# Single-precision "replicated" (float32r) operands and a wider row for the matmuls that sum messages over repeated source nodes

A Trainium2 kernel in raw Bass, reviewed for correctness before it was run.

## The reference

~~~python
import numpy as np
import jax
import jax.numpy as jnp
def _softmax(x, axis=-1):
    return jax.nn.softmax(x, axis=axis)
def _gelu(x):
    return jax.nn.gelu(x, approximate=True)
def _silu(x):
    return jax.nn.silu(x)
def _sigmoid(x):
    return jax.nn.sigmoid(x)
def _layernorm(x, axis=-1, eps=1e-05):
    m = jnp.mean(x, axis=axis, keepdims=True)
    v = jnp.var(x, axis=axis, keepdims=True)
    return (x - m) / jnp.sqrt(v + eps)
def _scatter_add(tgt, idx, src, axis=0):
    return tgt.at[idx].add(src)
def _segment_sum(src, seg, n):
    return jax.ops.segment_sum(src, seg, n)
kernel_name = 'mk_gnn_resnorm_d1_gnn_r8_ed59f7'
def setup_inputs(seed: int=0):
    np.random.seed(seed)
    _w = jnp.asarray
    def _rec_inputs():
        import jax
        import jax.numpy as jnp
        _gk = jax.random.key(seed)
        x = -0.0006008 + 1.001 * jax.random.normal(jax.random.fold_in(_gk, 1), (6250, 128), jnp.float32)
        src = jax.random.randint(jax.random.fold_in(_gk, 2), (200000,), 0, 6250, jnp.int32)
        dst = jnp.minimum((6250 * jax.random.uniform(jax.random.fold_in(_gk, 3), (200000,)) ** 2.0).astype(jnp.int32), 49999)
        _o = jnp.argsort(dst, stable=True)
        src = src[_o]
        dst = dst[_o]
        edge_attr_20 = jax.random.uniform(jax.random.fold_in(_gk, 12), (200000, 20), jnp.float32, 0.0, 1)
        edge_weight = jax.random.uniform(jax.random.fold_in(_gk, 13), (200000,), jnp.float32, 0.0, 0.999998)
        return (x, src, dst, edge_attr_20, edge_weight)
    x, src, dst, edge_attr_20, edge_weight = _rec_inputs()
    def _L0_gnn_setup():
        import jax, jax.numpy as jnp
        import numpy as np
        N_ATOMS = 2500
        N_EDGES = 80000
        N_BASIS = 128
        N_RBF = 20
        N_FILT = 128
        def ssp(v):
            return jax.nn.softplus(v) - jnp.log(2.0).astype(v.dtype)
        key = jax.random.key(seed)
        ks = jax.random.split(key, 16)
        s = lambda fan_in: 1.0 / np.sqrt(fan_in)
        return {'x': jax.random.normal(ks[0], (N_ATOMS, N_BASIS), dtype=jnp.float32), 'f_ij': jax.random.uniform(ks[1], (N_EDGES, N_RBF), dtype=jnp.float32), 'rcut_ij': jax.random.uniform(ks[2], (N_EDGES,), dtype=jnp.float32), 'idx_i': jax.random.randint(ks[3], (N_EDGES,), 0, N_ATOMS), 'idx_j': jax.random.randint(ks[4], (N_EDGES,), 0, N_ATOMS), 'W_in2f': jax.random.normal(ks[5], (N_BASIS, N_FILT), dtype=jnp.float32) * s(N_BASIS), 'W_filt1': jax.random.normal(ks[6], (N_RBF, N_FILT), dtype=jnp.float32) * s(N_RBF), 'b_filt1': jnp.zeros((N_FILT,), dtype=jnp.float32), 'W_filt2': jax.random.normal(ks[7], (N_FILT, N_FILT), dtype=jnp.float32) * s(N_FILT), 'b_filt2': jnp.zeros((N_FILT,), dtype=jnp.float32), 'W_out1': jax.random.normal(ks[8], (N_FILT, N_BASIS), dtype=jnp.float32) * s(N_FILT), 'b_out1': jnp.zeros((N_BASIS,), dtype=jnp.float32), 'W_out2': jax.random.normal(ks[9], (N_BASIS, N_BASIS), dtype=jnp.float32) * s(N_BASIS), 'b_out2': jnp.zeros((N_BASIS,), dtype=jnp.float32)}
    _L0_gnn_all = _L0_gnn_setup()
    _L0_gnn_in = {k: v for k, v in _L0_gnn_all.items() if k in ('W_in2f', 'W_filt1', 'b_filt1', 'W_filt2', 'b_filt2', 'W_out1', 'b_out1', 'W_out2', 'b_out2')}
    del _L0_gnn_all
    return {'x': x, 'src': src, 'dst': dst, 'edge_attr_20': edge_attr_20, 'edge_weight': edge_weight, 'L0_gnn_W_in2f': _L0_gnn_in['W_in2f'], 'L0_gnn_W_filt1': _L0_gnn_in['W_filt1'], 'L0_gnn_b_filt1': _L0_gnn_in['b_filt1'], 'L0_gnn_W_filt2': _L0_gnn_in['W_filt2'], 'L0_gnn_b_filt2': _L0_gnn_in['b_filt2'], 'L0_gnn_W_out1': _L0_gnn_in['W_out1'], 'L0_gnn_b_out1': _L0_gnn_in['b_out1'], 'L0_gnn_W_out2': _L0_gnn_in['W_out2'], 'L0_gnn_b_out2': _L0_gnn_in['b_out2']}
def reference(x, src, dst, edge_attr_20, edge_weight, L0_gnn_W_in2f, L0_gnn_W_filt1, L0_gnn_b_filt1, L0_gnn_W_filt2, L0_gnn_b_filt2, L0_gnn_W_out1, L0_gnn_b_out1, L0_gnn_W_out2, L0_gnn_b_out2):
    import jax
    import jax.numpy as jnp
    def _L0_gnn_ref(x, f_ij, rcut_ij, idx_i, idx_j, W_in2f, W_filt1, b_filt1, W_filt2, b_filt2, W_out1, b_out1, W_out2, b_out2):
        import jax, jax.numpy as jnp
        import numpy as np
        N_ATOMS = 2500
        N_EDGES = 80000
        N_BASIS = 128
        N_RBF = 20
        N_FILT = 128
        def ssp(v):
            return jax.nn.softplus(v) - jnp.log(2.0).astype(v.dtype)
        n_atoms = x.shape[0]
        h = x @ W_in2f
        Wij = ssp(f_ij @ W_filt1 + b_filt1) @ W_filt2 + b_filt2
        Wij = Wij * rcut_ij[:, None]
        x_ij = h[idx_j] * Wij
        agg = jax.ops.segment_sum(x_ij, idx_i, num_segments=n_atoms)
        out = ssp(agg @ W_out1 + b_out1) @ W_out2 + b_out2
        return out
    x = _layernorm(x + _L0_gnn_ref(x, edge_attr_20, edge_weight, src, dst, L0_gnn_W_in2f, L0_gnn_W_filt1, L0_gnn_b_filt1, L0_gnn_W_filt2, L0_gnn_b_filt2, L0_gnn_W_out1, L0_gnn_b_out1, L0_gnn_W_out2, L0_gnn_b_out2), axis=-1)
    return x
_drawn_inputs = setup_inputs
def setup_inputs(seed=0):
    import zlib
    import numpy as np
    out = dict(_drawn_inputs(seed))
    spreads = {'L0_gnn_b_filt1': (0.0, 0.1),
     'L0_gnn_b_filt2': (0.0, 0.1),
     'L0_gnn_b_out1': (0.0, 0.1),
     'L0_gnn_b_out2': (0.0, 0.1)}
    factors = {}
    for name, (base, spread) in spreads.items():
        noise = np.random.default_rng([zlib.crc32(name.encode()), seed]).standard_normal(out[name].shape)
        drawn = base * np.exp(spread * noise) if base else spread * noise
        out[name] = jnp.asarray(drawn.astype(out[name].dtype))
    for name, factor in factors.items():
        out[name] = (out[name] * factor).astype(out[name].dtype)
    return out
~~~

## The kernel before

This version passed the check below.

Parts that the change does not touch are left out, as marked.

~~~python
import math
from contextlib import ExitStack
import concourse.bass as bass
import numpy as np
from concourse import mybir
from concourse.alu_op_type import AluOpType as ALU
P = 128
NODES, DIM, RBF = 6250, 128, 20
EDGES = 200000
TILES = 4
GROUP = TILES * P
GROUPS = -(-EDGES // GROUP)
QUAD = 4
UNIT = 24
ROUTED_AT = (3, 6, 10, 13, 17, 20, 23)
PER_UNIT = len(ROUTED_AT)
FIRST_ROUTED = 3
ROUTE_PLAN = {3: {(1, 2): (0,), (1, 3): (1,), (2, 0): (2,), (2, 1): (3,), (2, 2): (4, 5), (2, 3): (6,)},
              4: {(2, 0): (0,), (2, 2): (1, 2), (2, 3): (3,), (3, 0): (4,), (3, 2): (5,), (3, 3): (6,)}}
UNITS = -(-GROUPS // UNIT)
SLOTS = UNITS * UNIT
QUADS = SLOTS // QUAD
EDGES_PAD = SLOTS * GROUP
REAL_TILES = -(-EDGES // P)
PEELED = 2
LOOPS = UNITS - 1 - PEELED
LAST_UNIT = (UNITS - 1) * UNIT
HALF = UNIT // 2
ROUTES = PER_UNIT * (UNITS - 1)
TABLES = 4
PER_QUAD = QUAD * TILES
PAIRS = (GROUPS + 1) // 2
STRIPS = 2
STRIP = P // STRIPS
SLOT_TILES = 7
BUCKETS = STRIPS * SLOT_TILES
BUCKET = 448
SLOT_ROWS = SLOT_TILES * P
MOVING = 3 * DIM + 2
RING = SLOT_TILES
ROW = DIM + 1
CHUNK = 4 * P
FULL_CHUNKS = NODES // CHUNK
NODE_ROWS = -(-NODES // P) * P
TABLE_ROWS = NODE_ROWS + P
WINDOW_ROWS = TABLE_ROWS
LAST_H = WINDOW_ROWS - FULL_CHUNKS * CHUNK
LAST_OUT = NODE_ROWS - FULL_CHUNKS * CHUNK
PAD_SRC = NODES
WINDOW_NODES = P // 3
ROUND = 1.5 * 2.0 ** 23
BAND = 32
WEIGHT_COL = HALF * TILES
WINDOW_COL = 2 * HALF * TILES
SLOT_COL = WINDOW_COL + HALF
COLS = SLOT_COL + 4 * TILES
LN2 = math.log(2.0)
EXP_ARG_MAX = 41.0
EPS = 1e-5
META_HOTS, META_STEPS = 20, 49
CONSTS = 10
BIAS_ROWS = 96
CHUNKS = FULL_CHUNKS + 1
CHUNK_FILL = 4
CHUNK_PAIRS = (FULL_CHUNKS - 2 - CHUNK_FILL) // 2
FIFTHS = 5
ZEROED = 16 * FIFTHS * TABLES
assert LAST_OUT == P and LAST_H == 2 * P and RBF < BAND and QUAD * BAND == P
assert TABLE_ROWS % (FIFTHS * P) == 0 and FULL_CHUNKS // 2 - 1 == FIFTHS
assert BUCKETS * BUCKET == NODE_ROWS > NODES and RING == PER_UNIT == SLOT_TILES and UNIT % 4 == 0 and HALF % 4 == 0
assert LAST_UNIT < GROUPS <= LAST_UNIT + 7
F32, BF16 = mybir.dt.float32, mybir.dt.bfloat16
I32, U16 = mybir.dt.int32, mybir.dt.uint16
ACT = mybir.ActivationFunctionType
AX_X = mybir.AxisListType.X
def number(g):
    return UNIT * g[0] + g[1]
def plus(g, n):
    return g[0], g[1] + n
def routed(i):
    return 0 <= i < LAST_UNIT and i % UNIT in ROUTED_AT
def plain(i):
    return i >= 0 and not routed(i)
def every(i):
    return i >= 0
def through(g, kind=every):
    return sum(map(kind, range(UNIT))) * g[0] + sum(map(kind, range(g[1] + 1)))
def last_before(g, kind, n=0):
    for i in range(g[1] - 1, -1, -1):
        if kind(i) and (n == 0 or (g[1] - i) % n == 0):
            return g[0], i
    return None
def exists(g):
    return not isinstance(g[0], int) or 0 <= g[1] < GROUPS
def is_at(g, n):
    return isinstance(g[0], int) and g[1] == n
def pair_of(g):
    return g[0], g[1] // 2
def through_pair(pair):
    return UNIT // 2 * pair[0] + (pair[1] + 1)
def quad_landed(quad):
    return 16 * (UNIT // QUAD // 2) * quad[0] + 16 * (quad[1] // 2 + 1)
def quad_number(quad):
    return UNIT // QUAD * quad[0] + quad[1]
def through_half(g):
    return 2 * g[0] + g[1] // HALF + 1
def table_adds(k, adds):
    return (adds - k + TABLES - 1) // TABLES
def unit_adds(g, kind, tile):
    return TILES * sum(kind(i) for i in range(g[1] // UNIT * UNIT, g[1])) + tile
def table_of(g, kind, tile):
    return unit_adds(g, kind, tile) % TABLES
def adds_before(g, kind, tile, k):
    per_unit = table_adds(k, TILES * sum(map(kind, range(UNIT))))
    return 16 * per_unit * g[0] + 16 * (g[1] // UNIT * per_unit + table_adds(k, unit_adds(g, kind, tile)))
def tiles_in(g):
    if isinstance(g[0], int):
        return max(0, min(TILES, REAL_TILES - g[1] * TILES))
    return TILES
def interval(g):
    i = g[1]
    if i < 0:
        return (g[0], 0), -1, 0
    if i >= LAST_UNIT:
        return (g[0], ROUTES), i - LAST_UNIT, 4
    m = sum(map(routed, range(i)))
    start = max([k for k in range(i) if routed(k)], default=-1) + 1
    return (g[0], m), i - start, min(k for k in range(i, i + UNIT) if routed(k)) - start + 1
def tiles_routed(g, place):
    m, j, groups = interval(g)
    if j < 0 or not routes(plus(m, -1)):
        return ()
    return ROUTE_PLAN[groups].get((j, place), ())
def group_of(r):
    return r[0], r[1] // PER_UNIT * UNIT + ROUTED_AT[r[1] % PER_UNIT]
def exists_pair(pair):
    return not isinstance(pair[0], int) or 0 <= pair[1] < PAIRS
def routes(r):
    return not isinstance(r[0], int) or 0 <= r[1] < ROUTES
def through_routed(r):
    return PER_UNIT * r[0] + (r[1] + 1)
def through_tile(r, k):
    return SLOT_TILES * PER_UNIT * r[0] + (SLOT_TILES * r[1] + k + 1)
def routed_for(m):
    return [r for r in range(m[1] - RING - 1, m[1] - 1) if routes((m[0], r))]
def left_over(e):
    return range(max(m for m in range(ROUTES + 1) if m % SLOT_TILES == e) - 1, ROUTES)
def taken(m, x):
    if isinstance(m[0], int) and m[1] > ROUTES:
        rest = left_over(m[1] - ROUTES - 1)
        return (m[0], rest[x]) if x < len(rest) else None
    r = plus(m, x - RING - 1)
    return r if routes(r) else None
def slot_tile(m):
    return m[1] - ROUTES - 1 if isinstance(m[0], int) and m[1] > ROUTES else m[1] % SLOT_TILES
def through_taken(m, x):
    before = sum(taken((0, n), y) is not None for n in range(m[1]) for y in range(RING))
    return RING * PER_UNIT * m[0] + (before + sum(taken((0, m[1]), y) is not None for y in range(x + 1)))
def first_taken(m):
    return min([x for x in range(RING) if taken(m, x) is not None], default=None)
def last_taken(m):
    return max([x for x in range(RING) if taken(m, x) is not None], default=None)
def through_adds(m, strip):
    return STRIPS * PER_UNIT * m[0] + (STRIPS * (m[1] - 2) + strip + 1)
def chunk_number(c):
    return 2 * c[0] + c[1]
def after_chunk(c):
    return 2 * c[0] + (c[1] + 1)
def landed_chunk(c):
    return 16 * c[0] + 16 * (c[1] // 2 + 1)
def is_chunk(c):
    return not isinstance(c[0], int) or 0 <= c[1] < CHUNKS
def is_last(c):
    return isinstance(c[0], int) and c[1] == CHUNKS - 1
def tiles_of(c):
    return LAST_OUT // P if is_last(c) else CHUNK // P
def build(nc, t):
    with ExitStack() as ctx:
        def sb(name, shape, dt):
            return ctx.enter_context(nc.sbuf_tensor(name, shape, dt))
        def sem(name):
            return ctx.enter_context(nc.semaphore(name))
        def dram(name, shape, dt):
            return nc.dram_tensor(name, shape, dt, kind="Internal").ap()
        dst16 = dram("dst16", (EDGES_PAD,), U16)
        src16 = dram("src16", (EDGES_PAD,), U16)
        base_d = dram("window_base", (SLOTS,), F32)
        spread_d = dram("window_spread", (SLOTS,), F32)
        h_parts = dram("h_parts", (WINDOW_ROWS, 3 * DIM), BF16)
        tables = [dram(f"table{k}", (TABLE_ROWS, DIM), F32) for k in range(TABLES)]
        arena = -(-nc.sbuf_base // 32) * 32
        sb("arena", [P, (70784 + 8 * TABLES * CHUNK) // 4 + 8], F32)
        def at(offset, name, shape, dt):
            return nc.alloc_sbuf_tensor_at(name, shape, dt, offset=arena + offset)
        ident = sb("ident", [P, P], F32)
        row_id = sb("row_id", [P, 1], F32)
        row_third = sb("row_third", [P, 1], F32)
        row_up = sb("row_up", [P, 1], F32)
        row_node = sb("row_node", [P, 1], F32)
        spare_row = sb("spare_row", [P, 1], F32)
        order_bits = sb("order_bits", [P, 1], I32)
        order_twice = sb("order_twice", [P, 1], F32)
        minus_ln2 = sb("minus_ln2", [P, P], F32)
        ones_bias = sb("ones_bias", [P, P], BF16)
        w_in = sb("w_in", [P, DIM], F32)
        w_f1 = sb("w_f1", [P, DIM], F32)
        w_f2 = sb("w_f2", [P, DIM], F32)
        w_o1 = sb("w_o1", [P, DIM], F32)
        w_o2 = sb("w_o2", [P, DIM], F32)
        b_o1 = sb("b_o1", [P, 1], F32)
        b_f2 = sb("b_f2", [P, DIM], F32)
        b_o2 = sb("b_o2", [P, DIM], F32)
        bias_f = sb("bias_f", [BIAS_ROWS, TILES, DIM], BF16)
        bias_o = sb("bias_o", [BIAS_ROWS, TILES, DIM], BF16)
        edge_cols = sb("edge_cols", [P, 2 * UNITS, COLS], F32)
        dst_low = sb("dst_low", [QUADS, QUAD], F32)
        dst_high = sb("dst_high", [QUADS, QUAD], F32)
        dst_spread = sb("dst_spread", [QUADS, QUAD], F32)
        base_row = sb("base_row", [1, SLOTS], I32)
        widest = sb("widest", [1, 1], F32)
        narrow = sb("narrow", [1, 1], I32)
        f_t = sb("f_t", [P, 2, GROUP], F32)
        dst_b = sb("dst_b", [P, QUAD, GROUP], U16)
        src_b = sb("src_b", [P, QUAD, TILES, P], U16)
        window = sb("window", [P, QUAD, DIM], BF16)
        cols = sb("cols", [P, 2, COLS], F32)
        pick = sb("pick", [P, 2, GROUP], BF16)
        same = sb("same", [P, 3, TILES, P], F32)
        message = sb("message", [P, 3, TILES, ROW], F32)
        total = sb("total", [P, QUAD, TILES, ROW], F32)
        moved = sb("moved", [P, QUAD, TILES], F32)
        index = sb("index", [P, QUAD, TILES], I32)
        dst_i = sb("dst_i", [P, 2, PER_QUAD], I32)
        x_rows_at = -(-nc.sbuf_base // 32) * 32
        sb("x_rows_space", [P, NODE_ROWS // P * DIM + 8], F32)
        x_rows = nc.alloc_sbuf_tensor_at("x_rows", [P, NODE_ROWS // P * DIM], F32, offset=x_rows_at)
        stats = sb("stats", [P, 2, 4, 6], F32)
        mean_var = sb("mean_var", [P, 2, 4, 2], F32)
        ln_var = sb("ln_var", [P, 2, 4], F32)
        inv_dev = sb("inv_dev", [P, 2, 4], F32)
        eps_col = sb("eps_col", [P, 1], F32)
        acc_t = sb("acc_t", [P, NODE_ROWS], F32)
        node_iota = sb("node_iota", [P, SLOT_ROWS], U16)
        earlier = sb("earlier", [P, P], BF16)
        ones_col = sb("ones_col", [P, 1], F32)
        rank_max = sb("rank_max", [P, 1], F32)
        crowded = sb("crowded", [P, 1], F32)
        crowd = sb("crowd", [1, 1], F32)
        local_parts = sb("local_parts", [P, ROUTES, TILES, 2], BF16)
        slot_node = sb("slot_node", [P, RING, SLOT_TILES], F32)
        src_i = at(0, "src_i", [P, SLOTS * TILES], I32)
        weight_c = at(6528, "weight_c", [P, SLOTS * TILES], F32)
        dst_g = at(13056, "dst_g", [QUADS, QUAD, GROUP], I32)
        src_g = at(21248, "src_g", [QUADS, QUAD, GROUP], I32)
        dst_g16 = at(29440, "dst_g16", [QUADS, QUAD * GROUP], U16)
        src_g16 = at(33536, "src_g16", [QUADS, QUAD * GROUP], U16)
        x_t = at(37632, "x_t", [P, 2, CHUNK], F32)
        h_out = at(41728, "h_out", [P, 2, 4, 3, DIM], BF16)
        h_rest = at(47872, "h_rest", [P, 2, 4, DIM], F32)
        bucket = at(51968, "bucket", [P, ROUTES * TILES], F32)
        local = at(53760, "local", [P, ROUTES * TILES], F32)
        src_r = at(55552, "src_r", [P, ROUTES * TILES], I32)
        in_bucket = at(58496, "in_bucket", [P, BUCKETS, ROUTES * TILES], BF16)
        rank = at(71040, "rank", [P, ROUTES * TILES], F32)
        rank_part = at(72832, "rank_part", [P, ROUTES * TILES], F32)
        bias_tmp = at(74880, "bias_tmp", [P, 2, 3, DIM], F32)
        bias_hi = at(77952, "bias_hi", [P, 2, 3, DIM], BF16)
        base_all = at(79488, "base_all", [P, SLOTS], F32)
        spread_row = at(81120, "spread_row", [1, SLOTS], F32)
        ring = at(0, "ring", [P, RING, SLOT_TILES, MOVING], BF16)
        scat_hot = at(37856, "scat_hot", [P, RING, BUCKET], BF16)
        route_hot = at(44128, "route_hot", [P, TILES, SLOT_ROWS], BF16)
        moving = at(51296, "moving", [P, TILES, MOVING], BF16)
        message_r = at(54400, "message_r", [P, TILES, DIM], F32)
        rest_r = at(56448, "rest_r", [P, TILES, DIM], F32)
        h_rows = at(0, "h_rows", [P, 2, TILES, 3, DIM], BF16)
        h_sum = at(6144, "h_sum", [P, 2, GROUP], F32)
        h_dst = at(70784, "h_dst", [P, 2, GROUP], F32)
        hidden = at(58496, "hidden", [P, QUAD, GROUP], F32)
        soft = at(66688, "soft", [P, 2, GROUP], F32)
        out_rows = at(0, "out_rows", [P, 2, CHUNK], F32)
        half_sum = at(44128, "half_sum", [P, 2, CHUNK], F32)
        agg_t = at(48224, "agg_t", [P, 2, CHUNK], F32)
        y_rows = at(52320, "y_rows", [P, 2, CHUNK], F32)
        parts = at(70784, "parts", [P, 2, TABLES, CHUNK], F32)
        zeros = nc.alloc_sbuf_tensor_at("zeros", [P, TABLE_ROWS // (FIFTHS * P) * DIM], F32, offset=x_rows_at)
        pre_psum = ctx.enter_context(nc.psum_tensor("pre_psum", [P, 2, GROUP], F32))
        both_psum = ctx.enter_context(nc.psum_tensor("both_psum", [P, 2, GROUP], F32))
        unit_psum = ctx.enter_context(nc.psum_tensor("unit_psum", [P, 2, GROUP], F32))
        total_psum = ctx.enter_context(nc.psum_tensor("total_psum", [P, 2, GROUP], F32))
        dst_loaded, src_loaded = sem("dst_loaded"), sem("src_loaded")
        src_cols_loaded, cols_loaded, consts_loaded = sem("src_cols_loaded"), sem("cols_loaded"), sem("consts_loaded")
        src_routed_loaded = sem("src_routed_loaded")
        zeros_made, tables_zeroed = sem("zeros_made"), sem("tables_zeroed")
        const_step, consts_made = sem("const_step"), sem("consts_made")
        dst16_made, src16_made, edges16_stored = sem("dst16_made"), sem("src16_made"), sem("edges16_stored")
        spans_made, spans_stored, spans_loaded = sem("spans_made"), sem("spans_stored"), sem("spans_loaded")
        dve_step = sem("dve_step")
        cols_made, window_cols_made, flag_made = sem("cols_made"), sem("window_cols_made"), sem("flag_made")
        order_made = sem("order_made")
        bias_mm, bias_made = sem("bias_mm"), sem("bias_made")
        x_t_loaded = [sem(f"x_t_loaded{b}") for b in range(2)]
        h_mm, h_hi, h_left, h_mid, h_lo = (sem(n) for n in ("h_mm", "h_hi", "h_left", "h_mid", "h_lo"))
        h_stored = [sem(f"h_stored{b}") for b in range(2)]
        f_loaded = [sem(f"f_loaded{b}") for b in range(2)]
        dst_b_loaded = [sem(f"dst_b_loaded{i}") for i in range(QUAD)]
        src_b_loaded = [sem(f"src_b_loaded{i}") for i in range(QUAD)]
        dst_i_loaded = [sem(f"dst_i_loaded{b}") for b in range(2)]
        window_loaded = [sem(f"window_loaded{i}") for i in range(QUAD)]
        pre_done, abs_done, exp_done = sem("pre_done"), sem("abs_done"), sem("exp_done")
        soft_done, hidden_done, filter_done = sem("soft_done"), sem("hidden_done"), sem("filter_done")
        cols_done, pick_done = sem("cols_done"), sem("pick_done")
        gather_done, h_dst_done = sem("gather_done"), sem("h_dst_done")
        same_done, moved_done, index_done = sem("same_done"), sem("moved_done"), sem("index_done")
        message_done, total_mm_done, total_done = sem("message_done"), sem("total_mm_done"), sem("total_done")
        table_added = [sem(f"table_added{k}") for k in range(TABLES)]
        rows_gathered = [sem(f"rows_gathered{b}") for b in range(2)]
        h_sum_step, pool_turns = sem("h_sum_step"), sem("pool_turns")
        x_rows_loaded = sem("x_rows_loaded")
        parts_loaded = [sem(f"parts_loaded{b}") for b in range(2)]
        e_half, e_agg_t, e_agg_sb = sem("e_half"), sem("e_agg_t"), sem("e_agg_sb")
        e_pre, e_clamp, e_exp, e_ln, e_hidden = (sem(n) for n in ("e_pre", "e_clamp", "e_exp", "e_ln", "e_hidden"))
        e_out, e_row, e_stats, e_aggr = sem("e_out"), sem("e_row"), sem("e_stats"), sem("e_aggr")
        e_ln_var, e_inv, e_norm = sem("e_ln_var"), sem("e_inv"), sem("e_norm")
        out_stored = [sem(f"out_stored{b}") for b in range(2)]
        meta_step, meta_mm, crowd_mm = sem("meta_step"), sem("meta_mm"), sem("crowd_mm")
        acc_zeroed = sem("acc_zeroed")
        hi_done, rest_done, mid_done, lo_done = (sem(n) for n in ("hi_done", "rest_done", "mid_done", "lo_done"))
        local_done, route_hot_done, route_mm_done = sem("local_done"), sem("route_hot_done"), sem("route_mm_done")
# ... lines 330 to 598 left out
        def _(act):
# ... lines 600 to 667 left out
            def copy_total(g, kind):
# ... lines 669 to 672 left out
                act.activation(total[:, g[1] % QUAD, :, :].rearrange("p (a k) d -> p a (k d)", a=2),
                               total_psum[:, :, 0:2 * ROW], ACT.Copy).then_inc(total_done, 1)
            def weigh_h_dst(g, kind):
                if not exists(g):
# ... lines 677 to 854 left out
                copy_total((0, 384), plain)
                split_mid((0, 111))
                soften_abs((0, 194))
                weigh_h_dst((0, 386), plain)
                soften_exp((0, 194))
                copy_total((0, 385), plain)
                soften_ln((0, 194))
                keep_slots((0, 112), 0)
                weigh_h_dst((0, 387), plain)
                keep_slots((0, 112), 1); keep_slots((0, 112), 2)
                copy_total((0, 386), plain)
                soften_abs((0, 195))
                keep_slots((0, 112), 3); keep_slots((0, 112), 4)
                weigh_h_dst((0, 388), plain)
                soften_exp((0, 195))
                keep_slots((0, 112), 5); keep_slots((0, 112), 6)
                copy_total((0, 387), plain)
                soften_ln((0, 195))
                weigh_h_dst((0, 389), plain)
                copy_total((0, 388), plain)
                weigh_h_dst((0, 390), plain)
                copy_total((0, 389), plain); copy_total((0, 390), plain)
            def step_general(g):
                if is_at(g, -2):
                    columns((0, 0), every)
                if g[1] % 2 == 0 and exists(plus(g, 2)):
                    soften_abs(pair_of(plus(g, 2)))
                    soften_exp(pair_of(plus(g, 2)))
                    soften_ln(pair_of(plus(g, 2)))
                if exists(plus(g, -1)):
                    copy_total(plus(g, -1), every)
                if g[1] >= 0 and g[1] % UNIT == 15 and exists(plus(g, UNIT - 15)):
                    columns(plus(g, UNIT - 15), every)
                if g[1] >= 0 and g[1] % UNIT == 3:
                    columns(plus(g, HALF - 3), every)
                if exists(g):
                    weigh_h_dst(g, every)
            with act.If(is_narrow):
                run_units(act, unit, rest)
            with act.Else():
                run_groups(act, step_general)
            def store_rows(c):
                b = c[1] % 2
                act.wait_ge(e_norm, after_chunk(c))
                if is_last(c):
                    full = FULL_CHUNKS * CHUNK
                    act.dma_start(t["out"][full:NODES, :], out_rows[0:NODES - full, b, 0:DIM]
                                  ).then_inc(out_stored[b], 16)
                else:
                    act.dma_start(t["out"][bass.ds(chunk_number(c) * CHUNK, CHUNK), :]
                                  .rearrange("(t p) d -> p t d", t=4),
                                  out_rows[:, b, :].rearrange("p (t d) -> p t d", d=DIM)).then_inc(out_stored[b], 16)
            def last_layers(i):
                if is_chunk(plus(i, -3)):
                    store_rows(plus(i, -3))
                c = plus(i, 1)
                if is_chunk(c):
                    b, n = c[1] % 2, tiles_of(c) * P
                    act.wait_ge(e_agg_t, after_chunk(c))
                    previous(act, e_pre, c, after_chunk)
                    act.activation(agg_t[:, b, 0:n], both_psum[:, b, 0:n], ACT.Copy).then_inc(e_agg_sb, 1)
                c = i
                if is_chunk(c):
                    b, n = c[1] % 2, tiles_of(c) * P
                    act.wait_ge(e_clamp, after_chunk(c))
                    act.activation(soft[:, b, 0:n], soft[:, b, 0:n], ACT.Exp).then_inc(e_exp, 1)
                    act.wait_ge(e_exp, after_chunk(c))
                    act.activation(soft[:, b, 0:n], soft[:, b, 0:n], ACT.Ln, bias=1.0).then_inc(e_ln, 1)
                c = plus(i, -1)
                if is_chunk(c):
                    b, tiles = c[1] % 2, tiles_of(c)
                    act.wait_ge(e_aggr, after_chunk(c))
                    previous(act, e_inv, c, after_chunk)
                    act.activation(ln_var[:, b, 0:tiles], mean_var[:, b, 0:tiles, 1], ACT.Ln, bias=eps_col[:, 0:1]
                                   ).then_inc(e_ln_var, 1)
                    act.wait_ge(e_ln_var, after_chunk(c))
                    previous(act, e_norm, c, after_chunk)
                    act.activation(inv_dev[:, b, 0:tiles], ln_var[:, b, 0:tiles], ACT.Exp, scale=-0.5
                                   ).then_inc(e_inv, 1)
            run_last_layers(act, last_layers)
            for b in range(2):
                act.wait_ge(out_stored[b], landed_chunk((0, CHUNKS - 1 - (CHUNKS - 1 - b) % 2)))
        @block.vector
        def _(dve):
            dve.wait_ge(dst_loaded, 16)
            dve.tensor_reduce(dst_low[:, :], dst_g[:, :, :], AX_X, ALU.min).then_inc(spans_made, 1)
            dve.tensor_reduce(dst_high[:, :], dst_g[:, :, :], AX_X, ALU.max).then_inc(dve_step, 1)
            dve.wait_ge(spans_made, 1)
            dve.wait_ge(dve_step, 1)
            dve.tensor_tensor(dst_spread[:, :], dst_high[:, :], dst_low[:, :], ALU.subtract).then_inc(spans_made, 1)
            dve.tensor_copy(dst_g16[:, :], dst_g[:, :, :].rearrange("p g e -> p (g e)")).then_inc(dst16_made, 1)
            dve.wait_ge(src_loaded, 16)
            dve.tensor_copy(src_g16[:, :], src_g[:, :, :].rearrange("p g e -> p (g e)")).then_inc(src16_made, 1)
            def make_order():
                dve.wait_ge(consts_made, CONSTS)
                dve.tensor_single_scalar(order_bits[:, :], order_bits[:, :], 23, op=ALU.arith_shift_left
                                         ).then_inc(order_made, 1)
                dve.wait_ge(order_made, 1)
                order = order_bits[:, 0:1].bitcast(F32)
                dve.tensor_scalar(order_twice[:, :], order, 2.0, None, ALU.mult).then_inc(order_made, 1)
                dve.tensor_copy(message[:, :, :, DIM:ROW].rearrange("p b k a -> p (b k a)"),
                                order.to_broadcast([P, 3 * TILES])).then_inc(order_made, 1)
                dve.tensor_scalar(row_third[:, :], row_id[:, :], 1.0, 1.0 / 3.0, ALU.subtract, ALU.mult
                                  ).then_inc(order_made, 1)
                dve.wait_ge(order_made, 4)
                dve.tensor_scalar(row_up[:, :], row_third[:, :], ROUND, None, ALU.add).then_inc(order_made, 1)
                dve.wait_ge(order_made, 5)
                dve.tensor_scalar(row_node[:, :], row_up[:, :], ROUND, None, ALU.subtract).then_inc(order_made, 1)
            def make_biases():
                dve.wait_ge(consts_loaded, 16 * 8)
                dve.wait_ge(bias_mm, 1)
                dve.tensor_tensor(bias_tmp[:, 0, 0, :], total_psum[:, 0, 0:DIM], b_f2[:, :], ALU.add
                                  ).then_inc(dve_step, 1)
                dve.tensor_tensor(bias_tmp[:, 1, 0, :], total_psum[:, 0, DIM:2 * DIM], b_o2[:, :], ALU.add
                                  ).then_inc(dve_step, 1)
                steps = 6
                for part in range(3):
                    dve.wait_ge(dve_step, steps)
                    dve.tensor_copy(bias_hi[:, :, part, :], bias_tmp[:, :, part, :]).then_inc(dve_step, 1)
                    steps += 1
                    if part < 2:
                        dve.wait_ge(dve_step, steps)
                        dve.tensor_tensor(bias_tmp[:, :, part + 1, :], bias_tmp[:, :, part, :], bias_hi[:, :, part, :],
                                          ALU.subtract).then_inc(dve_step, 1)
                        steps += 1
                dve.memset(bias_f[:, :, :], 0.0).then_inc(dve_step, 1)
                dve.memset(bias_o[:, :, :], 0.0).then_inc(dve_step, 1)
                dve.wait_ge(dve_step, steps + 2)
                for which, dest in enumerate((bias_f, bias_o)):
                    for part in range(3):
                        q = 32 * part
                        dve.tensor_copy(dest[q:q + 1, :, :], bias_hi[q:q + 1, which:which + 1, part, :]
                                        .to_broadcast([1, TILES, DIM])).then_inc(bias_made, 1)
            def place_routed():
                dve.wait_ge(src_routed_loaded, 16)
                dve.wait_ge(consts_made, CONSTS)
                dve.tensor_scalar(rank_part[:, :], src_r[:, :], 0.5 - BUCKET / 2, 1.0 / BUCKET, ALU.add, ALU.mult
                                  ).then_inc(meta_step, 1)
                dve.wait_ge(meta_step, 1)
                dve.tensor_scalar(rank[:, :], rank_part[:, :], ROUND, None, ALU.add).then_inc(meta_step, 1)
                dve.wait_ge(meta_step, 2)
                dve.tensor_scalar(bucket[:, :], rank[:, :], ROUND, None, ALU.subtract).then_inc(meta_step, 1)
                dve.wait_ge(meta_step, 3)
                for b in range(BUCKETS):
                    dve.tensor_scalar(in_bucket[:, b, :], bucket[:, :], float(b), None, ALU.is_equal
                                      ).then_inc(meta_step, 1)
                dve.scalar_tensor_tensor(local[:, :], bucket[:, :], -float(BUCKET), src_r[:, :], ALU.mult, ALU.add
                                         ).then_inc(meta_step, 1)
                steps = 3 + BUCKETS + 1
                dve.wait_ge(meta_step, steps)
                nodes = local[:, :].rearrange("p (g k) -> p g k", k=TILES)
                dve.tensor_copy(local_parts[:, :, :, 0], nodes).then_inc(meta_step, 1)
                steps += 1
                dve.wait_ge(meta_step, steps)
                dve.tensor_tensor(local_parts[:, :, :, 1], nodes, local_parts[:, :, :, 0], ALU.subtract
                                  ).then_inc(meta_step, 1)
                steps += 1
                assert steps == META_HOTS
                for b in range(BUCKETS):
                    dve.wait_ge(meta_mm, b + 1)
                    part = rank if b == 0 else rank_part
                    dve.wait_ge(meta_step, steps)
                    dve.tensor_tensor(part[:, :], unit_psum[:, b % 2, 0:ROUTES * TILES], in_bucket[:, b, :], ALU.mult
                                      ).then_inc(meta_step, 1)
                    steps += 1
                    if b:
                        dve.wait_ge(meta_step, steps)
                        dve.tensor_tensor(rank[:, :], rank[:, :], rank_part[:, :], ALU.add).then_inc(meta_step, 1)
                        steps += 1
                assert steps == META_STEPS - 2
                dve.wait_ge(meta_step, steps)
                places = (bucket[:, :].rearrange("p (u c) -> p u c", c=PER_UNIT * TILES),
                          rank[:, :].rearrange("p (u c) -> p u c", c=PER_UNIT * TILES))
                slots = edge_cols[:, 0:2 * (UNITS - 1), SLOT_COL:COLS].rearrange("p (u h) c -> p u h c", h=2)
                n = FIRST_ROUTED * TILES
                for half, c, d in ((0, slice(0, n), slice(0, n)), (1, slice(n, PER_UNIT * TILES), slice(0, 4 * TILES))):
                    dve.scalar_tensor_tensor(slots[:, :, half, d], places[0][:, :, c], float(STRIP), places[1][:, :, c],
                                             ALU.mult, ALU.add).then_inc(meta_step, 1)
                dve.memset(slots[:, :, 0, n:4 * TILES], 0.0).then_inc(meta_step, 1)
                dve.memset(edge_cols[:, 2 * (UNITS - 1):2 * UNITS, SLOT_COL:COLS], 0.0).then_inc(meta_step, 1)
                dve.tensor_reduce(rank_max[:, :], rank[:, :], AX_X, ALU.max).then_inc(meta_step, 1)
                dve.wait_ge(meta_step, steps + 5)
                dve.tensor_scalar(crowded[:, :], rank_max[:, :], float(STRIP) - 0.5, None, ALU.is_gt
                                  ).then_inc(meta_step, 1)
            def judge_windows():
                dve.wait_ge(spans_loaded, 32)
                dve.wait_ge(order_made, 6)
                dve.tensor_scalar(edge_cols[:, :, WINDOW_COL:WINDOW_COL + HALF],
                                  base_all[:, :].rearrange("p (h i) -> p h i", i=HALF), row_node[:, 0:1], None, ALU.add
                                  ).then_inc(window_cols_made, 1)
                dve.tensor_scalar(base_row[:, :], base_all[0:1, :], 3.0, None, ALU.mult).then_inc(dve_step, 1)
                dve.tensor_reduce(widest[:, :], spread_row[:, :], AX_X, ALU.max).then_inc(dve_step, 1)
                dve.wait_ge(dve_step, 3)
                dve.wait_ge(crowd_mm, 1)
                dve.tensor_scalar(crowd[:, :], unit_psum[0:1, 0, 0:1], float(EDGES), widest[:, :], ALU.mult, ALU.add
                                  ).then_inc(dve_step, 1)
                dve.wait_ge(dve_step, 4)
                dve.tensor_scalar(narrow[:, :], crowd[:, :], float(WINDOW_NODES) - 0.5, None, ALU.is_lt
                                  ).then_inc(flag_made, 1)
            def split_h(c, tiles):
                b = c[1] % 2
# ... lines 1056 to 1073 left out
            def compare_src(g, kind):
# ... lines 1075 to 1080 left out
                src = cols[:, g[1] // HALF % 2, i:i + TILES].unsqueeze(2).to_broadcast([P, TILES, P])
                dve.tensor_tensor(same[:, g[1] % 3, :, :], src_b[:, g[1] % QUAD, :, :], src, ALU.is_equal
                                  ).then_inc(same_done, 1)
            def compare_dst(g):
# ... lines 1085 to 1110 left out
            def multiply(g, kind):
# ... lines 1112 to 1115 left out
                if kind(g[1]):
                    done_with(dve, total_mm_done, g, kind, 3)
                    dest = message[:, g[1] % 3, :, 0:DIM]
                else:
                    r = interval(g)[0]
# ... lines 1121 to 1509 left out
        def _(pe):
# ... lines 1511 to 1571 left out
            def sum_repeated(g, kind):
# ... lines 1573 to 1578 left out
                for k in range(TILES):
                    d = slice(k % 2 * ROW, (k % 2 + 1) * ROW)
                    last = pe.matmul(total_psum[:, k // 2, d], same[:, b, k, :], message[:, b, k, :],
                                     start=True, stop=True)
                last.then_inc(total_mm_done, 1)
# ... lines 1584 to 1854 left out
def kernel(x, src, dst, edge_attr_20, edge_weight, L0_gnn_W_in2f, L0_gnn_W_filt1, L0_gnn_b_filt1, L0_gnn_W_filt2,
# ... lines 1856 to 1869 left out
    arrays = {
# ... lines 1871 to 1879 left out
        "w_in": L0_gnn_W_in2f, "w_f1": np.tile(band, (QUAD, 1)),
# ... lines 1881 to 1885 left out
    t = {n[3:]: nc.dram_tensor(n, a.shape, mybir.dt.from_np(a.dtype), kind="ExternalInput").ap()
         for n, a in arrays.items()}
    t["out"] = nc.dram_tensor("out", (NODES, DIM), F32, kind="ExternalOutput").ap()
# ... lines 1889 to 1891 left out
~~~

## The change

The matmuls in `sum_repeated` add up the messages of edges in one tile that share a source node. The change declares both operands, `same` and `message`, as float32r, so the PE takes the float32r path instead of plain fp32. A message row grows from 129 to 130 columns, which gives every slice an even length and an even start. The order column stays at index `DIM` and is filled once, and the totals and their PSUM slices follow the new `ROW`.

~~~diff
--- before.py
+++ after.py
@@ -37,9 +37,9 @@
 BUCKET = 448
 SLOT_ROWS = SLOT_TILES * P
 MOVING = 3 * DIM + 2
 RING = SLOT_TILES
-ROW = DIM + 1
+ROW = DIM + 2
 CHUNK = 4 * P
 FULL_CHUNKS = NODES // CHUNK
 NODE_ROWS = -(-NODES // P) * P
 TABLE_ROWS = NODE_ROWS + P
@@ -224,10 +224,10 @@
         src_b = sb("src_b", [P, QUAD, TILES, P], U16)
         window = sb("window", [P, QUAD, DIM], BF16)
         cols = sb("cols", [P, 2, COLS], F32)
         pick = sb("pick", [P, 2, GROUP], BF16)
-        same = sb("same", [P, 3, TILES, P], F32)
-        message = sb("message", [P, 3, TILES, ROW], F32)
+        same = sb("same", [P, 3, TILES, P], mybir.dt.float32r)
+        message = sb("message", [P, 3, TILES, ROW], mybir.dt.float32r)
         total = sb("total", [P, QUAD, TILES, ROW], F32)
         moved = sb("moved", [P, QUAD, TILES], F32)
         index = sb("index", [P, QUAD, TILES], I32)
         dst_i = sb("dst_i", [P, 2, PER_QUAD], I32)
@@ -951,9 +951,9 @@
                                          ).then_inc(order_made, 1)
                 dve.wait_ge(order_made, 1)
                 order = order_bits[:, 0:1].bitcast(F32)
                 dve.tensor_scalar(order_twice[:, :], order, 2.0, None, ALU.mult).then_inc(order_made, 1)
-                dve.tensor_copy(message[:, :, :, DIM:ROW].rearrange("p b k a -> p (b k a)"),
+                dve.tensor_copy(message[:, :, :, DIM:DIM + 1].rearrange("p b k a -> p (b k a)"),
                                 order.to_broadcast([P, 3 * TILES])).then_inc(order_made, 1)
                 dve.tensor_scalar(row_third[:, :], row_id[:, :], 1.0, 1.0 / 3.0, ALU.subtract, ALU.mult
                                   ).then_inc(order_made, 1)
                 dve.wait_ge(order_made, 4)
~~~

## The check

The check is the build for the chip, then a run in the instruction-level simulator with its race detector on. The run must end, and the outputs must be finite and agree with the reference within bounds. The ways it can end:

A. it passes
B. a data race: two accesses to the same memory (SBUF, PSUM or DRAM) that nothing orders, a PSUM bank conflict among them
C. a semaphore race: a wait that different increments can meet, or an increment or clear that is not ordered with a wait and can change what the wait sees
D. deadlock or hang: instructions wait on each other for ever, whether the build finds the cycle, the simulator stops, or the run times out
E. NaN or inf turns up in an output or on the way
F. wrong values: finite, but they differ from the reference by more than the check allows
G. a read of memory that was never written or still holds another tile's data, or an access out of bounds
H. the build refuses the kernel: no space, an operand or instruction that the hardware rules do not allow, or a check of the builder such as low-precision accumulation
I. the chip stops the program with an error

## The review, before the run

**Initialisation of the wider row (highest risk).** `message` is now `[P, 3, TILES, 130]`. Two writers are visible. `multiply` writes `dest = message[:, g[1] % 3, :, 0:DIM]`, which is columns 0 to 127. `make_order` writes `message[:, :, :, DIM:DIM + 1]`, which is column 128. Column 129 has no writer.

Before the change the second write was `DIM:ROW` with `ROW = DIM + 1`, so the two writes covered the whole row. The edit narrows that slice to `DIM:DIM + 1` while `ROW` grows, and the diff adds no memset.

`message` is allocated with `sb(...)` after the arena. No `at(...)` view or `x_rows_at` view overlays it, so no earlier tensor can have left finite bytes there. The 12 pad words per partition (3 buffers by 4 tiles) are never-written memory.

**Who reads it.** `sum_repeated` passes `message[:, b, k, :]` as the moving operand, all 130 columns. The first such matmul therefore reads 128 partitions of unwritten words, which the simulator fills with NaN.

A moving column only affects its own output column, so columns 0 to 128 of each total stay correct. Columns 129 and 259 of each `total_psum` half become NaN. `copy_total` then copies `total_psum[:, :, 0:2 * ROW]` into `total`, NaN included. If the scatter and the `moved` test use only columns 0 to 128, the final output could stay finite. The unwritten read happens anyway, in both the narrow path and the general path.

**PSUM.** Two rows per bank are 2 × 130 = 260 fp32, below 512. The slices are 0:130 and 130:260, both starting on even columns. Each matmul has `start=True, stop=True`. The Trainium skill's PSUM page says `first_mm` clears written bits and not data, so the second matmul in a bank does not harm the first one's result. Safe.

**Shapes.** In `copy_total`, `total[:, q, :, :]` viewed as two runs of 260 matches `0:2 * ROW`. The order copy is 3·4·1 = 12 elements against `to_broadcast([P, 3 * TILES])`. Both match. A hidden `DIM:ROW` slice of `total` would now be two wide, and the excerpt cannot exclude that.

**Space.** `message` grows by 48 bytes per partition and `total` by 64. Adding up the allocations gives about 205,000 bytes per partition against roughly 208 KiB usable. Safe.

**Dtypes at build.** Both matmul operands are float32r together. Their visible producers (`compare_src`, the order copy and `multiply`) write through the float32r tensors. The even width and start suit a restriction on that path. A refusal over an engine writing float32r remains possible.

**Semaphores and races.** No wait or increment changes. `order_made` still receives the same six increments. `same_done`, `message_done`, `total_mm_done` and `total_done` keep their counts, and the three-deep reuse through `done_with(dve, total_mm_done, g, kind, 3)` is untouched. A faster matmul changes only timing. No new race or deadlock is visible.

**Numerics.** `same` holds 0 or 1 and the order column holds powers of two, both exact under a shorter mantissa. Message values may lose bits, but the sums stay fp32 in PSUM and the layer norm follows. Error beyond the bounds is unlikely.

**Least trusted place:** column `DIM + 1` of `message`, read by `message[:, b, k, :]` and written nowhere. It could be reported as an uninitialised read or as a NaN on the way; the cause is the read.

A 0.10, B 0.01, C 0.01, D 0.01, E 0.27, F 0.03, G 0.43, H 0.13, I 0.01.

Forecast: G.

## The result

The version read memory that it had not written, or went out of bounds.

~~~text
RuntimeError: Attempt to read data for sbuf tensor message (id: 41) accessed memory that's partially uninitialized
~~~

## The repair

A later version passed the same check. Against the failing version:

~~~diff
--- before.py
+++ after.py
@@ -946,20 +946,20 @@
             dve.wait_ge(src_loaded, 16)
             dve.tensor_copy(src_g16[:, :], src_g[:, :, :].rearrange("p g e -> p (g e)")).then_inc(src16_made, 1)
             def make_order():
                 dve.wait_ge(consts_made, CONSTS)
                 dve.tensor_single_scalar(order_bits[:, :], order_bits[:, :], 23, op=ALU.arith_shift_left
                                          ).then_inc(order_made, 1)
                 dve.wait_ge(order_made, 1)
                 order = order_bits[:, 0:1].bitcast(F32)
                 dve.tensor_scalar(order_twice[:, :], order, 2.0, None, ALU.mult).then_inc(order_made, 1)
-                dve.tensor_copy(message[:, :, :, DIM:DIM + 1].rearrange("p b k a -> p (b k a)"),
-                                order.to_broadcast([P, 3 * TILES])).then_inc(order_made, 1)
+                dve.tensor_copy(message[:, :, :, DIM:ROW].rearrange("p b k a -> p (b k) a"),
+                                order.unsqueeze(1).to_broadcast([P, 3 * TILES, 2])).then_inc(order_made, 1)
                 dve.tensor_scalar(row_third[:, :], row_id[:, :], 1.0, 1.0 / 3.0, ALU.subtract, ALU.mult
                                   ).then_inc(order_made, 1)
                 dve.wait_ge(order_made, 4)
                 dve.tensor_scalar(row_up[:, :], row_third[:, :], ROUND, None, ALU.add).then_inc(order_made, 1)
                 dve.wait_ge(order_made, 5)
                 dve.tensor_scalar(row_node[:, :], row_up[:, :], ROUND, None, ALU.subtract).then_inc(order_made, 1)
             def make_biases():
                 dve.wait_ge(consts_loaded, 16 * 8)
                 dve.wait_ge(bias_mm, 1)
~~~

## Why

**Cause.** The change sets `ROW = DIM + 2`, so a row of `message` has 130 words, columns 0 to 129. The visible writers cover only 129 of them. `multiply` takes `dest = message[:, g[1] % 3, :, 0:DIM]`, which is columns 0 to 127. `make_order` fills `message[:, :, :, DIM:DIM + 1]`, which is column 128.

In the passing version the second slice was `DIM:ROW` with `ROW = DIM + 1`, so the two writes covered the whole row. The change widened the row and at the same time replaced the symbolic end with a fixed `DIM + 1`. The new column 129 got no writer in the lines shown. That is 3 × 4 = 12 words in each partition out of 3 × 4 × 130 = 1560.

**How the message comes about.** `sum_repeated` hands the PE `message[:, b, k, :]`, all 130 columns. When a matmul takes such a row after both writers are done, 129 words per partition are written and one is not. This fits "partially uninitialized" in the tool's text, which also names the tensor `message`. No view printed above shares its space, so none of them could have put bytes in column 129. The simulator stopped at the read, before any question of values arose.

**The repair.** The changed lines are the destination `message[:, :, :, DIM:ROW].rearrange("p b k a -> p (b k) a")` and the source `order.unsqueeze(1).to_broadcast([P, 3 * TILES, 2])`. The slice ends at `ROW` again, so columns 128 and 129 of all 12 rows receive the order value. With `multiply`, every word of the row then has a writer before the matmul.

The new grouping follows from the width. Two adjacent words in each row of 130 cannot be merged with the row step into one dimension, while `b` and `k` can. The source is therefore broadcast to `[P, 12, 2]`.

This is a cure and not a silencing. The moving operand is fully defined, and column 129 of each total becomes a copy of the sum in column 128. The copy is still one instruction with one increment of `order_made`, so `dve.wait_ge(order_made, 4)` and the later waits keep their counts.

**What is not to blame.** The repair keeps float32r on `same` and `message` and keeps `ROW = DIM + 2`, and that version passed. The build, the PSUM slices of 260 words and the accuracy of float32r here are therefore sound within the check. Filling column 129 with zero would also define it (not run).

**Not settled.** The message names no instruction, so the link to `message[:, b, k, :]` rests on it being the visible reader of the whole row. Which branch, narrow or general, reached it first is not shown. Nor is it shown whether float32r needs the even width.

## On a chip

Probably no harm would reach the output: the SBUF word would hold whatever was left there, and since a matmul computes `lhsT.T @ rhs` (the Trainium skill's TensorE page), moving column 129 affects only column 129 of each total. Whether any line that is left out uses that column of `total` is not shown, and no chip run is shown.

## The review in hindsight

The review named the fault and chose the right letter. The deciding step was to list the writers of `message` by column and set them against the new width: columns 0 to 127, column 128, and "Column 129 has no writer." It then checked that no view overlays the tensor, so the words are unwritten, and that the reader takes the whole row, so they are read.

One weight was too generous. E got 0.27 on the path through `total_psum` and `copy_total`, but the read in `sum_repeated` comes before any value derived from column 129 exists. A check on the read fires there first, and the message is indeed about a read of `message`.

The side judgements held: the repaired version kept float32r and the 130-word row and passed, so the doubts about a build refusal and about accuracy did not come true.

## What to carry to other kernels

When a row is padded to suit a dtype or an instruction, list every writer of that tensor by column and compare the union with what the readers take. A reader that uses `:` widens by itself with the constant, while a writer with a fixed end does not. Padding that no later step needs must still be written before an instruction such as this matmul reads across it, because the simulator refuses such a read whether or not the value matters.
